# A change to a kernel

A Trainium2 kernel in Tile for eight cores. Each change is traced through the code before it is run; then its result is given, and at the end why.

## The inputs

From the reference program:

~~~python
kernel_name = 'mk_vit_tower_d1_tok_img1024_r4_315dd4'
~~~

The reference program's inputs, by name, type and shape, before any split over the cores:

~~~text
x: bfloat16 [32, 64, 64, 3]
L0_tok_weight: bfloat16 [256, 768]
L0_attn_Wq: bfloat16 [256, 1024]
L0_attn_Wk: bfloat16 [256, 1024]
L0_attn_Wv: bfloat16 [256, 1024]
L0_attn_Wo: bfloat16 [1024, 256]
L0_attn_bo: bfloat16 [256]
L0_ffn_gate_w: bfloat16 [256, 8]
L0_ffn_gate_b: bfloat16 [8]
L0_ffn_w1: bfloat16 [8, 256, 512]
L0_ffn_b1: bfloat16 [8, 512]
L0_ffn_w2: bfloat16 [8, 256, 512]
L0_ffn_b2: bfloat16 [8, 512]
L0_ffn_wg: bfloat16 [8, 512, 512]
L0_ffn_bg: bfloat16 [8, 512]
L0_ffn_w3: bfloat16 [8, 512, 256]
L0_ffn_b3: bfloat16 [8, 256]
~~~

## The kernel

This version passes the check below.

~~~python
from contextlib import ExitStack
import concourse.tile as tile
from concourse import mybir
BF = mybir.dt.bfloat16
F16 = mybir.dt.float16
F32 = mybir.dt.float32
F32R = mybir.dt.float32r
I32 = mybir.dt.int32
U32 = mybir.dt.uint32
ALU = mybir.AluOpType
ACTF = mybir.ActivationFunctionType
AX = mybir.AxisListType
GROUPS = [list(range(8))]
CORES = ("core_a", "core_b", "hbm")
SCALE = 1.0 / ((1.0 / 256**0.5) * 768**0.5)
EPS = 1e-5
BANK = 2048
def input_shard_spec():
    e = (CORES, None)
    return {
        "x": (CORES, None, None, None),
        "L0_ffn_w1": (CORES, None, None),
        "L0_ffn_b1": e,
        "L0_ffn_w2": (CORES, None, None),
        "L0_ffn_b2": e,
        "L0_ffn_wg": (CORES, None, None),
        "L0_ffn_bg": e,
        "L0_ffn_w3": (CORES, None, None),
    }
def kernel(tc: tile.TileContext, ins: dict, outs: list) -> None:
    nc = tc.nc
    out = outs[0]
    with (
        tc.sbuf_pool(name="sb", bufs=1) as sb,
        tc.psum_pool(name="ps", bufs=1) as ps,
        tc.manual_schedule(),
    ):
        def S(name, shape, dt=BF):
            return sb.tile(shape, dt, name=name)
        def P(name, bank, shape, dt=F32):
            return ps.tile(shape, dt, name=name, offset=bank * BANK)
        V, A, G, T = nc.vector, nc.scalar, nc.gpsimd, nc.tensor
        def load(name, key, rearr, shape, eng, **kw):
            t = S(name, shape)
            h = ins[key]
            src = h[tuple(slice(None) for _ in h.shape)]
            eng.dma_start(out=t[:], in_=src.rearrange(rearr, **kw))
            return t
        xt = S("xt", [64, 768])
        wn = S("wn", [128, 2, 768])
        nc.sync.dma_start(out=xt[:], in_=ins["x"][:, :, :, :].rearrange("b (s r) w h -> (b s) (r w h)", r=4))
        wsrc = ins["L0_tok_weight"][:, :].rearrange("(a p) d -> p a d", p=128)
        for n in range(3):
            nc.sync.dma_start(out=wn[:, :, 256 * n : 256 * n + 256], in_=wsrc[:, :, 256 * n : 256 * n + 256])
        wq = load("wq", "L0_attn_Wq", "(k p) n -> p k n", [128, 2, 1024], nc.sync, p=128)
        wk = load("wk", "L0_attn_Wk", "(k p) n -> p k n", [128, 2, 1024], nc.sync, p=128)
        brow = S("brow", [14, 128])
        nc.sync.dma_start(out=brow[12:14, :], in_=ins["L0_attn_bo"][:].rearrange("(f p) -> f p", p=128))
        for n, k in enumerate(("L0_ffn_b1", "L0_ffn_b2", "L0_ffn_bg")):
            nc.sync.dma_start(out=brow[4 * n : 4 * n + 4, :], in_=ins[k][:, :].rearrange("o (f p) -> (o f) p", p=128))
        wv = load("wv", "L0_attn_Wv", "(k p) n -> p k n", [128, 2, 1024], nc.sync, p=128)
        wo = load("wo", "L0_attn_Wo", "(k p) n -> p k n", [128, 8, 256], nc.sync, p=128)
        gw = load("gw", "L0_ffn_gate_w", "(k p) n -> p k n", [128, 2, 8], nc.sync, p=128)
        gbb = S("gbb", [64, 8])
        nc.sync.dma_start(out=gbb[:], in_=ins["L0_ffn_gate_b"][:].unsqueeze(0).broadcast_to([64, 8]))
        w2 = load("w2", "L0_ffn_w2", "o (k p) n -> p (o k) n", [128, 2, 512], nc.sync, p=128)
        w1 = load("w1", "L0_ffn_w1", "o (k p) n -> p (o k) n", [128, 2, 512], nc.sync, p=128)
        wg = load("wg", "L0_ffn_wg", "o (k p) n -> p (o k) n", [128, 4, 512], nc.sync, p=128)
        w3 = load("w3", "L0_ffn_w3", "o (k p) n -> p (o k) n", [128, 4, 256], nc.sync, p=128)
        zt = S("zt", [128, 512])
        for n in range(2):
            V.memset(zt[:, 256 * n : 256 * n + 256], 0.0)
        scr = S("scr", [1, 2], F32)
        V.memset(scr[:], 0.0)
        epsb = S("epsb", [128, 1], F32)
        V.memset(epsb[:], EPS)
        A.preload_act_table_set("natural_log_exp_and_others")
        eps1 = S("eps1", [128, 1], F32)
        V.memset(eps1[:], EPS / SCALE**2)
        def warm(name, bank, *cols):
            d = P(name, bank, [128, 512])
            for n in cols:
                T.matmul(d[:, 0:n], zt[:, 0:128], zt[:, 0:n], start=True, stop=True)
        idf = S("idf", [128, 128], F32)
        idb = S("idb", [128, 128])
        G.memset(idf[:], 0.0)
        G.affine_select(out=idf[:], in_=idf[:], compare_op=ALU.not_equal, fill=1.0, base=0, pattern=[[-1, 128]], channel_multiplier=1)
        V.tensor_copy(idb[:], idf[:])
        half = S("half", [128, 1], F32)
        G.memset(half[:], -0.5)
        pidx = S("pidx", [128, 1], I32)
        G.iota(pidx[:], pattern=[[0, 1]], base=0, channel_multiplier=1)
        kio = S("kio", [128, 4, 16], F32)
        G.iota(kio[:], pattern=[[0, 4], [1, 16]], base=0, channel_multiplier=0, allow_small_or_imprecise_dtypes=True)
        eio = S("eio", [64, 8], F32)
        G.iota(eio[:], pattern=[[1, 8]], base=0, channel_multiplier=0, allow_small_or_imprecise_dtypes=True)
        qbd = S("qbd", [128, 8, 4, 2, 16], F32)
        G.memset(qbd[:], 0.0)
        qmask = S("qmask", [64, 16], F32)
        tmask = S("tmask", [128, 4, 2, 16])
        V.memset(tmask[:], 0.0)
        V.tensor_reduce(out=qmask[:], in_=idf[:64, :64].rearrange("p (t q) -> p q t", t=4), axis=AX.X, op=ALU.add)
        qi = S("qi", [128, 1], I32)
        V.tensor_scalar(out=qi[:], in0=pidx[:], scalar1=15, scalar2=None, op0=ALU.bitwise_and)
        qf = S("qf", [128, 1], F32)
        V.tensor_copy(qf[:], qi[:])
        mneg = S("mneg", [128, 4, 16])
        V.tensor_scalar(out=mneg[:], in0=kio[:], scalar1=qf[:], scalar2=-1e30, op0=ALU.is_gt, op1=ALU.mult)
        yP = S("yP", [128, 2, 64], F32)
        yrest = S("yrest", [128, 2, 64], F32)
        ysq = S("ysq", [128, 2, 64], F32)
        yps = S("yps", [128, 3, 2, 128])
        yss = S("yss", [128, 2, 2, 128])
        yr = S("yr", [128, 2, 128], F32R)
        gwx = S("gwx", [128, 2, 9])
        web = S("web", [128, 128])
        dmat = S("dmat", [128, 4, 128])
        weq = S("weq", [128, 8, 16])
        b3 = S("b3", [128, 256])
        for t in (yps[:], yss[:], yr[:].bitcast(F32), web[:], weq[:], b3[:], dmat[:]):
            G.memset(t, 0.0)
        G.memset(gwx[:, :, 8:9], 1.0 / 256)
        onesb = S("onesb", [128, 128])
        G.memset(onesb[:], 1.0 / 256)
        idr = S("idr", [128, 128], F32R)
        onesr = S("onesr", [128, 128], F32R)
        G.memset(onesr[:].bitcast(F32), 1.0 / 256)
        meanw = S("meanw", [128, 2], F32R)
        V.memset(meanw[:].bitcast(F32), 1.0 / 256)
        nc.sync.dma_start(out=b3[0:8], in_=ins["L0_ffn_b3"][:, :])
        warm("wm0", 3, *[256] * 10, *[32] * 8)
        for t in range(4):
            G.tensor_copy(tmask[:, t, int(t == 1), :], idf[:, 16 * t : 16 * t + 16])
        G.tensor_copy(idr[:], idf[:])
        nidb = S("nidb", [128, 128])
        G.tensor_scalar(out=nidb[:], in0=idf[:], scalar1=-1.0, scalar2=None, op0=ALU.mult)
        xq = S("xq", [64, 4, 4, 48])
        V.tensor_copy(xq[:], xt[:].rearrange("n (r q c) -> n q r c", r=4, q=4))
        xf = xq[:].rearrange("n q r c -> n q (r c)")
        px = [P(f"px{u}", 2 + 3 * u, [128, 3, 2, 16, 2]) for u in range(2)]
        even, odd = (idb[:64, :64].rearrange("p (m d) -> p d m", d=2)[:, d, :] for d in range(2))
        xT = S("xT", [128, 7, 64])
        V.memset(xT[:, 6], 0.0)
        wT = S("wT", [128, 6, 256])
        wsh = S("wsh", [128, 6], F16)
        def wturn(c):
            pw = P(f"pw{c}", (0, 1, 6, 7, 0, 1)[c], [128, 256], BF)
            for a in range(2):
                T.transpose(pw[:, a * 128 : a * 128 + 128], wn[:, a, c * 128 : c * 128 + 128], idb[:])
            with nc.allow_low_precision(reason="the sum is rounded once, at the end"):
                if c not in (1, 4):
                    V.tensor_scalar(out=wT[:, c], in0=pw[:], scalar1=1.0, scalar2=0.0, op0=ALU.mult, op1=ALU.add, accum_out=wsh[:, c : c + 1])
                else:
                    A.activation(wT[:, c], pw[:], ACTF.Copy, accum_out=wsh[:, c : c + 1])
        for t, lo, sel in ((0, 0, even), (2, 64, odd)):
            for q in range(4):
                T.matmul(px[q // 2][:, t, q % 2], xf[:, q, lo : lo + 128], sel, start=True, stop=True)
        for q in range(4):
            T.matmul(px[q // 2][0:64, 1, q % 2], xf[:, q, 128:192], even, start=True, stop=True)
            T.matmul(px[q // 2][64:128, 1, q % 2], xf[:, q, 0:64], odd, start=True, stop=True)
        xTn = S("xTn", [128, 6, 64])
        def half_of(t, u, g):
            return t[:, 0:6].rearrange("p (g c) (n q) -> p g c q n", g=2, q=4)[:, g, :, 2 * u : 2 * u + 2]
        for u in range(2):
            for g in range(2):
                (A.copy, V.tensor_copy)[u](half_of(xT, u, g), px[u][:, :, :, :, g])
        def xneg(u):
            for g in range(2):
                A.mul(half_of(xTn, u, g), px[u][:, :, :, :, g], 1.0 / 256)
        xneg(0)
        for c in range(6):
            wturn(c)
            if c == 1:
                xneg(1)
        pxT = P("pxT", 3, [128, 2, 64])
        def xmm(c):
            for k in range(2):
                T.matmul(
                    pxT[:, k], wT[:, c, k * 128 : k * 128 + 128], xT[:, c], start=c + k == 0, stop=c == 5, skip_group_check=True
                )
        pmb = P("pmb", 2, [128, 64])
        def mean(c):
            T.matmul(pmb[:], wsh[:, c : c + 1].broadcast_to([128, 128]), xTn[:, c], start=c == 0, stop=c == 5)
        for c in range(4):
            xmm(c)
        for c in range(4):
            mean(c)
        for c in range(4, 6):
            xmm(c)
            mean(c)
        every = [S(f"every{k}", [128, 8, 64]) for k in range(2)]
        yin = S("yin", [128, 4, 256])
        fin = S("fin", [64, 8, 256])
        aparts = ((0, 0, 32), (0, 32, 64), (1, 0, 64))
        parts = ((0, 2, 0, 32), (2, 3, 32, 16), (3, 4, 48, 16))
        yparts = [yin[:, a:b] for a, b, _, _ in parts]
        fparts = [fin[p : p + n] for _, _, p, n in parts]
        stack = ExitStack()
        cc = stack.enter_context(
            tc.collective(replica_groups=GROUPS, shared_outs=[*(every[k][:, :, a:b] for k, a, b in aparts), *yparts, *fparts], sems=8)
        )
        s_ag, s_a2a, s_fin = cc.sems[0:3], cc.sems[3:6], (cc.sems[6], cc.sems[7], cc.sems[7])
        x2 = S("x2", [128, 2, 4, 2, 16])
        xc1 = S("xc1", [128, 2, 64], F32)
        x2v = x2[:].rearrange("p k i d q -> p (k i) d q")
        x4 = xc1[:].rearrange("p k (i q) -> p (k i) q", i=4)
        mb = S("mb", [128, 64], F32)
        mb2 = mb[:].unsqueeze(1).broadcast_to([128, 2, 64])
        V.tensor_copy(mb[:], pmb[:])
        V.tensor_tensor(
            out=x2[:, :, :, 0, :], in0=pxT[:].rearrange("p k (i q) -> p k i q", i=4),
            in1=mb2.rearrange("p k (i q) -> p k i q", i=4), op=ALU.subtract,
        )
        V.tensor_tensor(out=xc1[:], in0=pxT[:], in1=mb2, op=ALU.subtract)
        xsq = S("xsq", [128, 2, 4, 2, 16], F32R)
        A.activation(xsq[:].rearrange("p k i d q -> p (k i) d q"), x4.unsqueeze(2).broadcast_to([128, 8, 2, 16]), ACTF.Square)
        V.tensor_tensor(out=x2v[:, :, 1, :], in0=x4, in1=x2v[:, :, 0, :], op=ALU.subtract)
        xhd = S("xhd", [128, 2, 4, 2, 16])
        for d in range(2):
            G.tensor_copy(xhd[:, :, :, d, :], x2[:, :, :, 0, :])
        kT = S("kT", [128, 8, 64], F32)
        lnv = S("lnv", [128, 65], F32)
        rsa = S("rsa", [128, 66], F32)
        rsb, rsv = rsa[:, 0:64], rsa[:, 64:66]
        def project(w, p, c0, c1, parts=(0, 1)):
            for n in parts:
                for c in range(c0, c1):
                    for k in range(2):
                        T.matmul(
                            p[:, c - c0], w[:, k, c * 128 : c * 128 + 128], x2[:, k, :, n, :],
                            start=n + k + c - c0 == 0, stop=n + k == 2, skip_group_check=True,
                        )
        pq = [P(f"pq{u}", 6 + u, [128, 4, 4, 16]) for u in range(2)]
        project(wq, pq[0], 0, 4, (0,))
        project(wq, pq[1], 4, 8, (0,))
        for u in range(2):
            project(wq, pq[u], 4 * u, 4 * u + 4, (1,))
            if u == 0:
                pvar = P("pvar", 5, [128, 66])
                for k in range(2):
                    T.matmul(
                        pvar[:, 0:64].rearrange("p (i q) -> p i q", i=4), onesr[:], xsq[:, k, :, 0, :],
                        start=k == 0, stop=k == 1, skip_group_check=True,
                    )
                for k in range(2):
                    T.matmul(
                        pvar[:, 64:66], xsq[:, k].rearrange("p i d q -> p (i d q)"), meanw[:],
                        start=False, stop=k == 1, skip_group_check=True,
                    )
            for j in range(2):
                A.copy(qbd[64 * j : 64 * j + 64, 4 * u : 4 * u + 4, :, j, :], pq[u][64 * j : 64 * j + 64])
                if u == 0 and j == 0:
                    A.activation(lnv[:], pvar[:, 0:65], ACTF.Ln, bias=eps1[:])
                elif u == 0:
                    A.activation(rsa[:, 0:65], lnv[:], ACTF.Exp, scale=-0.5)
        G.tensor_scalar(out=rsv[:, 1:2], in0=rsv[:, 0:1], scalar1=0.125, scalar2=None, op0=ALU.mult)
        pk = [P(f"pk{u}", u, [128, 4, 64]) for u in range(2)]
        project(wk, pk[0], 0, 4, (0,))
        project(wk, pk[0], 0, 4, (1,))
        project(wk, pk[1], 4, 8)
        for u in range(2):
            V.tensor_tensor(out=kT[:, 4 * u : 4 * u + 4], in0=pk[u][:], in1=rsb.unsqueeze(1).broadcast_to([128, 4, 64]), op=ALU.mult)
        pb = P("pb", 6, [128, 14], BF)
        T.transpose(pb[:], brow[:], idb[:14, :14])
        bcol = S("bcol", [128, 14], F32)
        A.copy(bcol[:], pb[:])
        mbs = S("mbs", [128, 64], F32)
        hTc = S("hTc", [128, 2, 64], F32)
        for k in range(2):
            G.tensor_scalar(
                out=hTc[:, k], in0=xc1[:, k], scalar1=SCALE, scalar2=bcol[:, 12 + k : 13 + k], op0=ALU.mult, op1=ALU.add
            )
        G.tensor_scalar(out=mbs[:], in0=mb[:], scalar1=SCALE, scalar2=None, op0=ALU.mult)
        pscs = [P(f"psc{u}", 2 + u, [128, 4, 16]) for u in range(2)]
        def scores(u):
            T.matmul(pscs[u][:], idb[:], mneg[:], start=True, stop=True)
            for c in range(4):
                for i in range(4):
                    T.matmul(
                        pscs[u][32 * i : 32 * i + 32, c, :], qbd[:, 4 * u + c, i], kT[:, 4 * u + c, 16 * i : 16 * i + 16],
                        start=False, stop=True, skip_group_check=True, tile_position=(0, 32 * i),
                    )
        pvs = []
        vh = S("vh", [128, 2, 4, 128], F16)
        vl = S("vl", [128, 2, 4, 128], F16)
        def vmm2(n, a, b, bank):
            p = P(f"pvd{n}{a}", bank, [128, b - a, 128])
            for k in range(2):
                T.matmul(
                    p[:], xhd[:, k].rearrange("p i d q -> p (i d q)"),
                    wv[:, k, n * 512 + 128 * a : n * 512 + 128 * b], start=k == 0, stop=k == 1,
                )
            return p
        def vlow(p, a, b):
            V.scalar_tensor_tensor(
                out=vl[:, 0, a:b], in0=p[:], scalar=rsv[:, 0:1], in1=vh[:, 0, a:b], op0=ALU.mult, op1=ALU.subtract
            )
        def vmm(n):
            pv = P(f"pv{n}", 5 - n, [128, 4, 128])
            for k in range(2):
                T.matmul(pv[:], x2[:, k], wv[:, k, n * 512 : n * 512 + 512], start=k == 0, stop=k == 1)
            pvs.append(pv)
        def two(t):
            return t.unsqueeze(2).broadcast_to([128, 4, 2, 16])
        sm_ = []
        for u in range(2):
            d = {n: S(f"{n}{u}", [128, 4], F32) for n in ("mx", "sm", "ri")}
            d.update({n: S(f"{n}{u}", [128, 4, 16], F32) for n in ("sc", "ex", "pr")})
            d["phl"] = S(f"phl{u}", [128, 4, 2, 16], F16)
            d["ph16"], d["pl16"] = (d["phl"][:, :, n] for n in range(2))
            d.update({n: S(f"{n}{u}", [128, 4, 32], F16) for n in ("pTh", "pTl")})
            sm_.append(d)
        def bc(t):
            return t[:].unsqueeze(2).broadcast_to([128, 4, 16])
        def s_max(u):
            V.tensor_reduce(out=sm_[u]["mx"][:], in_=pscs[u][:], axis=AX.X, op=ALU.max)
        def s_sub(u):
            V.tensor_tensor(out=sm_[u]["sc"][:], in0=pscs[u][:], in1=bc(sm_[u]["mx"]), op=ALU.subtract)
            A.activation(sm_[u]["ex"][:], sm_[u]["sc"][:], ACTF.Exp, scale=rsv[:, 1:2])
        def s_sum(u):
            V.tensor_reduce(out=sm_[u]["sm"][:], in_=sm_[u]["ex"][:], axis=AX.X, op=ALU.add)
        def s_rec(u):
            V.reciprocal(sm_[u]["ri"][:], sm_[u]["sm"][:])
        def s_mul(u):
            V.tensor_tensor(out=sm_[u]["ph16"], in0=sm_[u]["ex"][:], in1=bc(sm_[u]["ri"]), op=ALU.mult)
            G.tensor_tensor(out=sm_[u]["pr"][:], in0=sm_[u]["ex"][:], in1=bc(sm_[u]["ri"]), op=ALU.mult)
            G.tensor_tensor(out=sm_[u]["pl16"], in0=sm_[u]["pr"][:], in1=sm_[u]["ph16"], op=ALU.subtract)
        def s_turn(u, a, b):
            V.transpose(sm_[u][b][:], a)
        scores(0)
        scores(1)
        vmm(0)
        vmm(1)
        pvd1 = vmm2(1, 0, 4, 6)
        pvd0 = vmm2(0, 0, 2, 7)
        s_max(0)
        s_sub(0)
        s_max(1)
        s_sub(1)
        s_sum(0)
        s_rec(0)
        s_sum(1)
        s_mul(0)
        s_rec(1)
        s_mul(1)
        s_turn(0, two(sm_[0]["ph16"]), "pTh")
        s_turn(1, two(sm_[1]["ph16"]), "pTh")
        for n in range(2):
            A.mul(vh[:, n], pvs[n][:], rsv[:, 0:1])
        v32 = S("v32", [128, 4, 128], F32)
        A.mul(v32[:], pvd1[:], rsv[:, 0:1])
        G.tensor_tensor(out=vl[:, 1], in0=v32[:], in1=vh[:, 1], op=ALU.subtract)
        poT = P("poT", 7, [128, 2, 64])
        pa = [P("pa0", 0, [128, 2, 32, 16]), P("pa1", 2, [128, 2, 32, 16])]
        def pvmm(vx, name, first, chunks):
            for c in chunks:
                for j in range(2):
                    for i in range(4):
                        T.matmul(
                            pa[i // 2][64 * j : 64 * j + 64, i % 2, c, :],
                            vx[32 * i : 32 * i + 32, c // 4, c % 4, 64 * j : 64 * j + 64],
                            sm_[c // 4][name][32 * i : 32 * i + 32, c % 4, 16 * j : 16 * j + 16],
                            start=first and c == chunks[0], stop=True, skip_group_check=True, tile_position=(32 * i, 64 * j),
                        )
        ah = S("ah", [128, 8, 4, 16], F16)
        al = S("al", [128, 8, 4, 16], F16)
        HALVES = (4, 0)
        CS = (4, 5, 6, 7, 0, 1, 2, 3)
        def apart(u, c, n=4):
            src = pa[u][:, :, c : c + n]
            return src, *(t[:, c : c + n, 2 * u : 2 * u + 2].rearrange("p c i q -> p i c q") for t in (ah, al))
        def lowpart(u, c, n):
            src, hi, lo = apart(u, c, n)
            V.tensor_tensor(out=lo, in0=src, in1=hi, op=ALU.subtract)
        pvmm(vh, "pTh", True, range(8))
        vlow(pvd0, 0, 2)
        pvd0 = vmm2(0, 2, 4, 5)
        for c in HALVES:
            src, hi, lo = apart(0, c)
            A.copy(hi, src)
            src, hi, lo = apart(1, c)
            V.tensor_copy(hi, src)
        def wout(a, first, chunks):
            for n, c in enumerate(chunks):
                for k in range(2):
                    T.matmul(
                        poT[:, k], wo[:, c, 128 * k : 128 * k + 128], a[:, c],
                        start=first and n + k == 0, stop=n == 7, skip_group_check=True,
                    )
        wout(ah, True, CS)
        A.preload_act_table_set("abs_reciprocal_sqrt_and_small")
        vlow(pvd0, 2, 4)
        yA = S("yA", [128, 2, 64], F32)
        yb = S("yb", [128, 2, 64])
        sqA = S("sqA", [128, 2, 64])
        xcA = S("xcA", [128, 2, 64], F32)
        m2 = S("m2", [128, 64], F16)
        rs2 = S("rs2", [128, 64], F32)
        mine = [S(f"mine{k}", [128, 64]) for k in range(2)]
        pmean = P("pmean", 5, [128, 64])
        pmsq = P("pmsq", 4, [128, 64])
        pcg = P("pcg", 5, [128, 8])
        warm("wm6", 6, 512, 512)
        s_turn(1, sm_[1]["phl"][:].rearrange("p c d q -> p c (d q)"), "pTl")
        V.tensor_tensor(out=yb[:], in0=poT[:], in1=hTc[:], op=ALU.add)
        V.tensor_tensor(out=sqA[:], in0=yb[:], in1=yb[:], op=ALU.mult)
        s_turn(0, sm_[0]["phl"][:].rearrange("p c d q -> p c (d q)"), "pTl")
        V.tensor_tensor(out=yA[:], in0=poT[:], in1=hTc[:], op=ALU.add)
        for k in range(2):
            T.matmul(pmean[:], onesb[:], yb[:, k], start=k == 0, stop=k == 1)
        pvmm(vl, "pTl", False, CS[:4])
        for k in range(2):
            T.matmul(pmsq[:], onesb[:], sqA[:, k], start=k == 0, stop=False)
        A.activation(m2[:], pmean[:], ACTF.Square)
        T.matmul(pmsq[:], nidb[:], m2[:], start=False, stop=True)
        V.tensor_tensor(out=xcA[:], in0=yA[:], in1=pmean[:].unsqueeze(1).broadcast_to([128, 2, 64]), op=ALU.subtract)
        A.activation(rs2[:], pmsq[:], ACTF.Abs_reciprocal_sqrt, bias=epsb[:])
        pvmm(vl, "pTl", False, CS[4:])
        lowpart(0, 0, 4)
        for k in range(2):
            V.tensor_tensor(out=mine[k][:], in0=xcA[:, k], in1=rs2[:], op=ALU.mult)
        agi = [
            cc.remote_dma_broadcast_einops(every[k][:, :, a:b], mine[k][:, a:b], remote_sem=s_ag[n], repeat="R p t -> S p R t")
            for n, (k, a, b) in enumerate(aparts)
        ]
        warm("wm8", 6, 512, 512)
        af = S("af", [128, 2, 4, 16], F32)
        src, hi, lo = apart(0, 4)
        A.copy(af[:], src)
        G.tensor_tensor(out=lo, in0=af[:], in1=hi, op=ALU.subtract)
        lowpart(1, 0, 4)
        lowpart(1, 4, 4)
        A.activation(scr[:, 1:2], scr[:, 0:1], ACTF.Silu)
        wout(al, False, range(8))
        for k in range(2):
            T.matmul(pcg[:], onesb[:], gw[:, k], start=k == 0, stop=k == 1)
        V.tensor_tensor(out=yP[:], in0=poT[:], in1=hTc[:], op=ALU.add)
        ncg = S("ncg", [64, 8], F32)
        G.tensor_copy(gwx[:, :, 0:8], gw[:])
        V.tensor_scalar(out=ncg[:], in0=pcg[0:64], scalar1=-256.0, scalar2=None, op0=ALU.mult)
        A.copy(yps[:, 0, :, 0:64], yP[:])
        A.activation(ysq[:], yP[:], ACTF.Square)
        A.copy(yss[:, 0, :, 0:64], ysq[:])
        V.tensor_tensor(out=yrest[:], in0=yP[:], in1=yps[:, 0, :, 0:64], op=ALU.subtract)
        V.tensor_copy(yps[:, 1, :, 0:64], yrest[:])
        V.tensor_tensor(out=yps[:, 2, :, 0:64], in0=yrest[:], in1=yps[:, 1, :, 0:64], op=ALU.subtract)
        V.tensor_tensor(out=yss[:, 1, :, 0:64], in0=ysq[:], in1=yss[:, 0, :, 0:64], op=ALU.subtract)
        G.tensor_tensor(
            out=yr[:, :, 0:64], in0=yP[:], in1=mbs[:].unsqueeze(1).broadcast_to([128, 2, 64]), op=ALU.add
        )
        z = S("z", [128, 4, 512])
        x2s = S("x2s", [128, 4, 512])
        def first_mm(f, k):
            if k == 0:
                p12[f] = P(f"p2_{f}", (6, 4, 2, 6)[f], [128, 512]), P(f"p1_{f}", (0, 1, 3, 0)[f], [128, 512])
            for p, w in zip(p12[f], (w2, w1)):
                T.matmul(p[:], w[:, k, f * 128 : f * 128 + 128], every[k][:], start=k == 0, stop=k == 1)
        def first_ev(f):
            p2, p1 = p12[f]
            A.activation(x2s[:, f], p2[:], ACTF.Identity, bias=bcol[:, 4 + f : 5 + f])
            V.scalar_tensor_tensor(out=z[:, f], in0=p1[:], scalar=bcol[:, f : f + 1], in1=x2s[:, f], op0=ALU.add, op1=ALU.mult)
        p12 = {}
        def first(f):
            if f == 0:
                p12[f] = P("p2_0", 6, [128, 512]), P("p1_0", 0, [128, 512])
                for n, (k, a, b) in enumerate(aparts):
                    cc.wait_inc(s_ag[n], agi[n], acquire=[every[k][:, :, a:b]])
                    for p, w in zip(p12[f], (w2, w1)):
                        T.matmul(
                            p[:].rearrange("p (r t) -> p r t", r=8)[:, :, a:b], w[:, k, 0:128], every[k][:, :, a:b],
                            start=n == 0, stop=k == 1, skip_group_check=True,
                        )
            else:
                for k in range(2):
                    first_mm(f, k)
            first_ev(f)
        for f in range(3):
            first(f)
        pg = P("pg", 5, [128, 10])
        for n in range(3):
            for k in range(2):
                T.matmul(pg[:, 0:9], yps[:, n, k], gwx[:, k], start=n + k == 0, stop=n + k == 3)
        pgq = P("pgq", 7, [128, 2])
        for n in range(2):
            for k in range(2):
                T.matmul(pgq[:], yss[:, n, k], onesb[:, 0:2], start=n + k == 0, stop=n + k == 2)
        lg = S("lg", [64, 8], F32)
        raw = S("raw", [64, 9], F32)
        ve3 = S("ve3", [64, 1], F32)
        rs3 = S("rs3", [64, 1], F32)
        V.tensor_copy(raw[:], pg[0:64, 0:9])
        V.scalar_tensor_tensor(out=ve3[:], in0=raw[:, 8:9], scalar=raw[:, 8:9], in1=pgq[0:64, 0:1], op0=ALU.mult, op1=ALU.subtract)
        V.tensor_scalar(out=ve3[:], in0=ve3[:], scalar1=-1.0, scalar2=EPS, op0=ALU.mult, op1=ALU.add)
        G.tensor_tensor(out=rs3[:], in0=ve3[:], in1=half[0:64], op=ALU.pow)
        first(3)
        s = S("s", [128, 4, 4, 8, 16])
        pgs = [P(f"pg{g}", (2, 3, 5, 7)[g], [128, 512]) for g in range(4)]
        def gmm(g, f):
            T.matmul(pgs[g][:], wg[:, f, g * 128 : g * 128 + 128], z[:, f], start=f == 0, stop=f == 3)
        for g in range(4):
            gmm(g, 0)
        for g in range(4):
            for f in range(1, 4):
                gmm(g, f)
        V.scalar_tensor_tensor(out=raw[:, 0:8], in0=ncg[:], scalar=raw[:, 8:9], in1=raw[:, 0:8], op0=ALU.mult, op1=ALU.add)
        V.scalar_tensor_tensor(out=lg[:], in0=raw[:, 0:8], scalar=rs3[:], in1=gbb[:], op0=ALU.mult, op1=ALU.add)
        m8 = S("m8", [64, 8], F32)
        V.max(m8[:], lg[:])
        i8 = S("i8", [64, 8], U32)
        V.max_index(i8[:], m8[:], lg[:])
        i8f = S("i8f", [64, 2], F32)
        V.tensor_copy(i8f[:], i8[:, 0:2])
        dm = S("dm", [64, 1], F32)
        V.tensor_tensor(out=dm[:], in0=m8[:, 0:1], in1=m8[:, 1:2], op=ALU.subtract)
        th = S("th", [64, 1], F32)
        def silu(g, lo, hi):
            A.activation(
                s[:, g, lo:hi].rearrange("p t r q -> p r t q"),
                pgs[g][:].rearrange("p (r t q) -> p r t q", r=8, t=4)[:, :, lo:hi],
                ACTF.Silu, bias=bcol[:, 8 + g : 9 + g],
            )
        silu(0, 0, 4)
        A.activation(th[:], dm[:], ACTF.Tanh, scale=0.5)
        silu(1, 0, 4)
        silu(2, 0, 4)
        silu(3, 0, 2)
        silu(3, 2, 4)
        pp = S("pp", [64, 2], F32)
        V.tensor_scalar(out=pp[:, 0:1], in0=th[:], scalar1=0.5, scalar2=0.5, op0=ALU.mult, op1=ALU.add)
        V.tensor_scalar(out=pp[:, 1:2], in0=th[:], scalar1=-0.5, scalar2=0.5, op0=ALU.mult, op1=ALU.add)
        we = S("we", [64, 8], F32)
        we2 = S("we2", [64, 8], F32)
        V.tensor_scalar(out=we[:], in0=eio[:], scalar1=i8f[:, 0:1], scalar2=pp[:, 0:1], op0=ALU.is_equal, op1=ALU.mult)
        V.tensor_scalar(out=we2[:], in0=eio[:], scalar1=i8f[:, 1:2], scalar2=pp[:, 1:2], op0=ALU.is_equal, op1=ALU.mult)
        V.tensor_tensor(out=we[:], in0=we[:], in1=we2[:], op=ALU.add)
        V.tensor_copy(web[0:64, 0:8], we[:])
        V.tensor_tensor(
            out=weq[0:64], in0=we[:].unsqueeze(2).broadcast_to([64, 8, 16]),
            in1=qmask[:].unsqueeze(1).broadcast_to([64, 8, 16]), op=ALU.mult,
        )
        pys = [P(f"py{t}", (4, 0, 1, 6)[t], [128, 256]) for t in range(4)]
        ysend = S("ysend", [128, 4, 256])
        def down(g, t):
            T.matmul(pys[t][:], s[:, g, t], w3[:, g], start=g == 0, stop=g == 3)
        weT = S("weT", [128, 128])
        pwe = P("pwe", 2, [128, 128])
        pD = P("pD", 3, [128, 4, 32])
        incs = []
        def send(u):
            a, b = parts[u][0:2]
            incs.append(cc.remote_dma_broadcast_einops(
                yin[:, a:b], ysend[:, a:b], remote_sem=s_a2a[u], rearrange="R (S q) t h -> S (R q) t h", sizes={"q": 16},
            ))
        for g in range(2):
            for t in range(2):
                down(g, t)
        T.matmul(pwe[:], web[:], idb[:], start=True, stop=True)
        T.matmul(pD[:], weq[:].rearrange("p r q -> p (r q)"), tmask[:], start=True, stop=True)
        V.tensor_copy(weT[:], pwe[:])
        V.tensor_copy(dmat[:, 0:2, 0:32], pD[:, 0:2])
        V.tensor_copy(dmat[:, 2, 32:48], pD[:, 2, 0:16])
        V.tensor_copy(dmat[:, 3, 48:64], pD[:, 3, 0:16])
        for g in range(2, 4):
            for t in range(2):
                down(g, t)
        V.tensor_copy(ysend[:, 0], pys[0][:])
        A.copy(ysend[:, 1], pys[1][:])
        send(0)
        for g in range(4):
            down(g, 2)
        V.tensor_copy(ysend[:, 2], pys[2][:])
        send(1)
        py3 = [pys[3], P("py3b", 5, [128, 64])]
        for e, (a, b) in enumerate(((0, 192), (192, 256))):
            for g in range(4):
                T.matmul(py3[e][:, 0 : b - a], s[:, g, 3], w3[:, g, a:b], start=g == 0, stop=g == 3)
            (V.tensor_copy, A.copy)[e](ysend[:, 3, a:b], py3[e][:, 0 : b - a])
        send(2)
        om = [S(f"om{u}", [64, 256]) for u in range(3)]
        def rest(p, lo, hi):
            T.matmul(p[:], weT[:], b3[:, lo:hi], start=True, stop=True)
            for k in range(lo // 128, hi // 128):
                T.matmul(
                    p[:, 128 * k - lo : 128 * k - lo + 128], yr[:, k], idr[:], start=False, stop=True, skip_group_check=True
                )
        pres = P("pres", 7, [128, 256])
        rest(pres, 0, 256)
        res = S("res", [64, 256], F32)
        A.copy(res[:], pres[0:64])
        accs = (
            ((P("pc0a", 3, [128, 128]), 0, 128), (P("pc0b", 2, [128, 128]), 128, 256)),
            ((P("pc1", 1, [128, 256]), 0, 256),),
            ((P("pc2a", 0, [128, 128]), 0, 128), (P("pc2b", 4, [128, 128]), 128, 256)),
        )
        for u in (0, 2):
            rest(*accs[u][1])
        def combine(u):
            a, b, p0, n = parts[u]
            cc.wait_inc(s_a2a[u], incs[u], acquire=[yparts[u]])
            lead = slice(p0 // 32 * 32, p0 + n)
            for m, (p, lo, hi) in enumerate(accs[u]):
                for t in range(a, b):
                    T.matmul(
                        p[:], dmat[:, t], yin[:, t, lo:hi], start=m == 0 and t == a, stop=t == b - 1, skip_group_check=True
                    )
                if m == 0:
                    V.tensor_tensor(out=om[u][lead, lo:hi], in0=p[lead], in1=res[lead, lo:hi], op=ALU.add)
                else:
                    A.copy(om[u][lead, lo:hi], p[lead])
            incs.append(
                cc.remote_dma_broadcast_einops(fparts[u], om[u][p0 : p0 + n], remote_sem=s_fin[u], repeat="R p h -> S p R h")
            )
        for u in range(3):
            combine(u)
        cc.wait_inc(s_fin[0], incs[3], acquire=[fparts[0]])
        cc.wait_inc(s_fin[1], incs[4] + incs[5], acquire=fparts[1:])
        stack.close()
        dst = out[:, :, :].rearrange("(r b) n h -> (b n) r h", r=8)
        nc.sync.dma_start(out=dst[0:32], in_=fin[0:32])
        nc.sync.dma_start(out=dst[32:64], in_=fin[32:64])
~~~

## The check

Each version is built for the chip and then run in the instruction-level simulator with its race detector on. The run must end, and the outputs must be finite and agree with the reference within bounds. A version can fail by a data race, a semaphore race, a deadlock, NaN or inf, wrong values, a read of memory that it has not written, or a refusal by the build. The simulator fills memory that was never written with NaN and refuses most reads of bytes that still belong to an earlier tile. Tile gives a tile its slot at its first write; tiles of one tag take their slots in the order in which the code first writes them, while other ready work may be reordered; a deadlock over slots is found when the kernel is built.

## Change 1, to the kernel above

~~~diff
--- before.py
+++ after.py
@@ -204,9 +204,7 @@
         xc1 = S("xc1", [128, 2, 64], F32)
         x2v = x2[:].rearrange("p k i d q -> p (k i) d q")
         x4 = xc1[:].rearrange("p k (i q) -> p (k i) q", i=4)
-        mb = S("mb", [128, 64], F32)
-        mb2 = mb[:].unsqueeze(1).broadcast_to([128, 2, 64])
-        V.tensor_copy(mb[:], pmb[:])
+        mb2 = pmb[:].unsqueeze(1).broadcast_to([128, 2, 64])
         V.tensor_tensor(
             out=x2[:, :, :, 0, :], in0=pxT[:].rearrange("p k (i q) -> p k i q", i=4),
             in1=mb2.rearrange("p k (i q) -> p k i q", i=4), op=ALU.subtract,
@@ -214,6 +212,8 @@
         V.tensor_tensor(out=xc1[:], in0=pxT[:], in1=mb2, op=ALU.subtract)
         xsq = S("xsq", [128, 2, 4, 2, 16], F32R)
         A.activation(xsq[:].rearrange("p k i d q -> p (k i) d q"), x4.unsqueeze(2).broadcast_to([128, 8, 2, 16]), ACTF.Square)
+        mbs = S("mbs", [128, 64], F32)
+        A.mul(mbs[:], pmb[:], SCALE)
         V.tensor_tensor(out=x2v[:, :, 1, :], in0=x4, in1=x2v[:, :, 0, :], op=ALU.subtract)
         xhd = S("xhd", [128, 2, 4, 2, 16])
         for d in range(2):
@@ -264,13 +264,11 @@
         T.transpose(pb[:], brow[:], idb[:14, :14])
         bcol = S("bcol", [128, 14], F32)
         A.copy(bcol[:], pb[:])
-        mbs = S("mbs", [128, 64], F32)
         hTc = S("hTc", [128, 2, 64], F32)
         for k in range(2):
             G.tensor_scalar(
                 out=hTc[:, k], in0=xc1[:, k], scalar1=SCALE, scalar2=bcol[:, 12 + k : 13 + k], op0=ALU.mult, op1=ALU.add
             )
-        G.tensor_scalar(out=mbs[:], in0=mb[:], scalar1=SCALE, scalar2=None, op0=ALU.mult)
         pscs = [P(f"psc{u}", 2 + u, [128, 4, 16]) for u in range(2)]
         def scores(u):
             T.matmul(pscs[u][:], idb[:], mneg[:], start=True, stop=True)
~~~

### Trace

1. Hunks in order.
   - Hunk 1 deletes SBUF tile `mb` and `V.tensor_copy(mb[:], pmb[:])`. It redefines `mb2` as a [128, 2, 64] broadcast view of `pmb`, PSUM bank 2. Both subtractions that use `mb2` are otherwise untouched.
   - Hunk 2 creates `mbs` earlier and adds `A.mul(mbs[:], pmb[:], SCALE)` after the Square on ScalarE.
   - Hunk 3 removes the old `mbs` creation and the GpSimd `tensor_scalar` that read `mb`.

2. Names. Does any remaining line read `mb`? It was read through `mb2` and by the removed GpSimd line. `mb2` now has a new base, and the later reader is `in1=mbs[:].unsqueeze(1).broadcast_to([128, 2, 64])` in `yr`. No dangling name is left.

3. Producers. `pmb` is written by six matmuls, `mean(0)` through `mean(5)`, with `start=c == 0` and `stop=c == 5`. Each names a [128, 64] fp32 output, so 256 bytes per partition of bank 2 are covered on all 128 partitions. The old copy read the same bytes after c = 5, and the new readers stand at the same place in the code. Every byte is written before the first read.

4. `mbs`. The old value was `mb` times `SCALE` in fp32, and the new one is `pmb` times `SCALE` on ScalarE. The Trainium skill's PSUM page lets ScalarE read PSUM, and the output is an fp32 [128, 64] SBUF tile. `yr` reads it much later on GpSimd, from SBUF, with the write preceding it in the code. The value is preserved.

5. Bank 2 neighbours. Can `A.mul` collide with the VectorE reads of `pmb`? The Square just before it on ScalarE reads `x4`, a view of `xc1`, which the second VectorE subtraction writes. ScalarE is a strict FIFO, and Square waits for that result, so both VectorE reads are over. The next VectorE line subtracts `x2v` from `x4`, entirely in SBUF. The next user of bank 2 is `psc0` through `scores(0)`. It needs `kT`, and its matmuls must also follow the recorded last access to the bank, now `A.mul`. That is an ordinary tile dependence between ScalarE and TensorE, with no cycle: `A.mul` needs only `pmb` and a place in its queue. The collision closes.

6. Operand legality of the two subtractions. First:
   `out=x2[:, :, :, 0, :], in0=pxT[:].rearrange("p k (i q) -> p k i q", i=4), in1=mb2.rearrange(...)`.
   Here `pxT` is `P("pxT", 3, [128, 2, 64])`, bank 3, and `mb2` is now a view of `P("pmb", 2, [128, 64])`, bank 2. Both are tensor inputs, shaped [128, 2, 4, 16] with a zero step over k on the second. Second: `out=xc1[:], in0=pxT[:], in1=mb2`, also bank 3 and bank 2. The engine is fixed as VectorE by `V`.

7. Is that allowed? The Trainium skill's PSUM page states that a VectorE instruction may take at most one tensor input from PSUM, and that with two the chip reads the second as zeros without an error. Its exemptions are pointer scalars and the match-value pairs; neither covers a [128, 2, 64] stream in `tensor_tensor`. The former `mb` in SBUF kept each subtraction at one PSUM input, and the change removes exactly that staging.

8. Consequence if it were executed. For the first element, middle element and last (k = 0 or 1, token 0, 31, 63), `x2` would become `pxT - 0` rather than `pxT - mean`. `xsq` would then hold uncentred squares, `hTc` would keep the mean, and `mbs` would add the scaled mean again in `yr`. Normalisation, attention and gate inputs would all be off. These values are finite. If instead the builder checks operands, neither instruction is ever issued.

9. Remaining places. Shapes match through the rearrange, since the broadcast k dimension is left alone and 64 splits into 4 by 16. Semaphores, collectives and remote buffers are untouched.

10. Weighing. The fault is certain on every schedule: two VectorE instructions with two PSUM tensor inputs each. A build-time operand check would meet it first. The printed code does not show that check, so finite wrong values from the zeroed mean are the alternative. The forecast is a refusal for an operand combination the hardware rules do not allow, with wrong values next.

Verdict before the run: the build refuses it (chance of passing: 9 in 100).

### Result

The version was refused by the build.

~~~text
AssertionError: tensor_tensor: in0 and in1 cannot both be in PSUM; an instruction reads at most one non-scalar input from PSUM (copy one to SBUF first)
~~~

## Why change 1 failed

Another version passed the same check. Against the failing version (the hunks that bear on the fault; 5 others are left out):

~~~diff
--- before.py
+++ after.py
@@ -204,16 +209,10 @@
         xc1 = S("xc1", [128, 2, 64], F32)
         x2v = x2[:].rearrange("p k i d q -> p (k i) d q")
         x4 = xc1[:].rearrange("p k (i q) -> p (k i) q", i=4)
-        mb2 = pmb[:].unsqueeze(1).broadcast_to([128, 2, 64])
-        V.tensor_tensor(
-            out=x2[:, :, :, 0, :], in0=pxT[:].rearrange("p k (i q) -> p k i q", i=4),
-            in1=mb2.rearrange("p k (i q) -> p k i q", i=4), op=ALU.subtract,
-        )
-        V.tensor_tensor(out=xc1[:], in0=pxT[:], in1=mb2, op=ALU.subtract)
+        V.tensor_copy(x2[:, :, :, 0, :], pxT[:].rearrange("p k (i q) -> p k i q", i=4))
+        V.tensor_copy(xc1[:], pxT[:])
         xsq = S("xsq", [128, 2, 4, 2, 16], F32R)
         A.activation(xsq[:].rearrange("p k i d q -> p (k i) d q"), x4.unsqueeze(2).broadcast_to([128, 8, 2, 16]), ACTF.Square)
-        mbs = S("mbs", [128, 64], F32)
-        A.mul(mbs[:], pmb[:], SCALE)
         V.tensor_tensor(out=x2v[:, :, 1, :], in0=x4, in1=x2v[:, :, 0, :], op=ALU.subtract)
         xhd = S("xhd", [128, 2, 4, 2, 16])
         for d in range(2):
@@ -264,11 +263,16 @@
         T.transpose(pb[:], brow[:], idb[:14, :14])
         bcol = S("bcol", [128, 14], F32)
         A.copy(bcol[:], pb[:])
+        mbs = S("mbs", [128, 64], F32)
         hTc = S("hTc", [128, 2, 64], F32)
         for k in range(2):
             G.tensor_scalar(
                 out=hTc[:, k], in0=xc1[:, k], scalar1=SCALE, scalar2=bcol[:, 12 + k : 13 + k], op0=ALU.mult, op1=ALU.add
             )
+        pmb = P("pmb", 5, [128, 64])
+        for c in range(6):
+            T.matmul(pmb[:], wsh[:, c : c + 1].broadcast_to([128, 128]), xT[:, c], start=c == 0, stop=c == 5)
+        A.mul(mbs[:], pmb[:], SCALE / 256)
         pscs = [P(f"psc{u}", 2 + u, [128, 4, 16]) for u in range(2)]
         def scores(u):
             T.matmul(pscs[u][:], idb[:], mneg[:], start=True, stop=True)
~~~

Change 1 deletes the SBUF staging `V.tensor_copy(mb[:], pmb[:])` and points `mb2` at `pmb` itself. Both subtractions then have `in0` from `pxT` (`P("pxT", 3, [128, 2, 64])`) and `in1` from `pmb` (`P("pmb", 2, [128, 64])`). Each is a `tensor_tensor` with two PSUM tensor inputs. The builder's assertion names `tensor_tensor` and says `in0` and `in1` cannot both be in PSUM. The first such instruction in code order is the one that writes `x2[:, :, :, 0, :]`, so likely that one raised it; the one that writes `xc1[:]` breaks the same rule.

The rule comes from the message, and the Trainium skill's PSUM page states it too: at most one tensor input of a VectorE instruction from PSUM. Different banks make no exception. In the starting kernel `mb` in SBUF kept each subtraction at one PSUM input.

The passing version cures it. In the printed hunks two one-input `V.tensor_copy` lines from `pxT` replace the subtractions; the mean is then presumably subtracted within `pxT` beforehand, in hunks left out here. `pmb` moves to bank 5, after `bcol`, and only `A.mul` reads it, for `mbs`.

On a chip. The build refuses this version, so no program exists and nothing reaches a chip.

The trace in hindsight. The forecast was right, and by the real cause. Steps 6 and 7 decided it: they set the two operands' memories side by side, banks 3 and 2, and applied the limit of one PSUM tensor input. Step 8 left open whether a build check exists, and step 10 ranked a refusal first although the printed code shows no such check; the assertion settles that the builder has one. The wrong values that step 8 followed were therefore never computed. The findings on `mbs` and on bank 2 order, steps 4 and 5, are not run, because the build stopped first.

To carry over. When a change removes a copy from PSUM to SBUF and lets a VectorE `tensor_tensor` read the PSUM tile directly, check where the other tensor input lives: both in PSUM is refused, even in different banks.
